# Pacing of the FFN lookup-table expansion across the slots of the attention pipeline

A Trainium2 kernel in Tile, reviewed for correctness before it was run.

## The reference

~~~python
import numpy as np
import jax
import jax.numpy as jnp
def _softmax(x, axis=-1):
    return jax.nn.softmax(x, axis=axis)
def _gelu(x):
    return jax.nn.gelu(x, approximate=True)
def _silu(x):
    return jax.nn.silu(x)
def _sigmoid(x):
    return jax.nn.sigmoid(x)
def _layernorm(x, axis=-1, eps=1e-05):
    m = jnp.mean(x, axis=axis, keepdims=True)
    v = jnp.var(x, axis=axis, keepdims=True)
    return (x - m) / jnp.sqrt(v + eps)
def _scatter_add(tgt, idx, src, axis=0):
    return tgt.at[idx].add(src)
def _segment_sum(src, seg, n):
    return jax.ops.segment_sum(src, seg, n)
kernel_name = 'mk_sandwich_d1_jaxref_r8_55a8c5'
def setup_inputs(seed: int=0):
    np.random.seed(seed)
    _w = jnp.asarray
    def _L0_attn_setup():
        import jax, jax.numpy as jnp
        import numpy as np
        B, S, HID = (2, 256, 256)
        NK, NV, DK, DV = (16, 32, 128, 128)
        KCONV, CHUNK, EPS = (4, 64, 1e-06)
        KEY_DIM = NK * DK
        VAL_DIM = NV * DV
        CONV_DIM = 2 * KEY_DIM + VAL_DIM
        def _forward(x, W_qkv, W_z, W_b, W_a, W_out, conv_w, dt_bias, A_log, norm_w):
            Bs, Ss, _ = x.shape
            mixed = jnp.einsum('bsh,ch->bsc', x, W_qkv)
            z = jnp.einsum('bsh,vh->bsv', x, W_z)
            b = jnp.einsum('bsh,nh->bsn', x, W_b)
            a = jnp.einsum('bsh,nh->bsn', x, W_a)
            xp = jnp.pad(mixed, ((0, 0), (KCONV - 1, 0), (0, 0)))
            conv = sum((xp[:, k:k + Ss, :] * conv_w[:, k] for k in range(KCONV)))
            mixed = jax.nn.silu(conv)
            q, k, v = jnp.split(mixed, [KEY_DIM, 2 * KEY_DIM], axis=-1)
            q = q.reshape(Bs, Ss, NK, DK)
            k = k.reshape(Bs, Ss, NK, DK)
            v = v.reshape(Bs, Ss, NV, DV)
            rep = NV // NK
            q = jnp.repeat(q, rep, axis=2)
            k = jnp.repeat(k, rep, axis=2)
            beta = jax.nn.sigmoid(b)
            g = -jnp.exp(A_log) * jax.nn.softplus(a + dt_bias)
            l2n = lambda t: t / jnp.maximum(jnp.linalg.norm(t, axis=-1, keepdims=True), 1e-12)
            q, k = (l2n(q), l2n(k))
            qT = jnp.swapaxes(q, 1, 2) * DK ** (-0.5)
            kT = jnp.swapaxes(k, 1, 2)
            vT = jnp.swapaxes(v, 1, 2)
            bT = jnp.swapaxes(beta, 1, 2)
            gT = jnp.swapaxes(g, 1, 2)
            N = Ss // CHUNK
            qc = qT.reshape(Bs, NV, N, CHUNK, DK)
            kc = kT.reshape(Bs, NV, N, CHUNK, DK)
            vc = vT.reshape(Bs, NV, N, CHUNK, DV)
            bc = bT.reshape(Bs, NV, N, CHUNK)
            gc = jnp.cumsum(gT.reshape(Bs, NV, N, CHUNK), axis=-1)
            v_beta = vc * bc[..., None]
            k_beta = kc * bc[..., None]
            tril = jnp.tril(jnp.ones((CHUNK, CHUNK), bool))
            strict = jnp.tril(jnp.ones((CHUNK, CHUNK), bool), -1)
            diff = gc[..., :, None] - gc[..., None, :]
            decay = jnp.exp(jnp.where(tril, diff, 0.0)) * tril
            A = -(jnp.einsum('bhnid,bhnjd->bhnij', k_beta, kc) * decay) * strict
            eye = jnp.eye(CHUNK, dtype=A.dtype)
            Tm = jax.scipy.linalg.solve_triangular(eye - A, jnp.broadcast_to(eye, A.shape), lower=True, unit_diagonal=True)
            u = jnp.einsum('bhnij,bhnjv->bhniv', Tm, v_beta)
            kcd = jnp.einsum('bhnij,bhnjd->bhnid', Tm, k_beta * jnp.exp(gc)[..., None])
            front = lambda t: jnp.moveaxis(t, 2, 0)
            xs = (front(qc), front(kc), front(u), front(kcd), front(decay), front(gc))
            S0 = jnp.zeros((Bs, NV, DK, DV), jnp.float32)
            def step(St, inp):
                q_i, k_i, u_i, kcd_i, dec_i, g_i = inp
                attn = jnp.einsum('bhid,bhjd->bhij', q_i, k_i) * dec_i
                v_new = u_i - jnp.einsum('bhid,bhdv->bhiv', kcd_i, St)
                inter = jnp.einsum('bhid,bhdv->bhiv', q_i * jnp.exp(g_i)[..., None], St)
                out_i = inter + jnp.einsum('bhij,bhjv->bhiv', attn, v_new)
                g_last = g_i[..., -1]
                St_new = St * jnp.exp(g_last)[..., None, None] + jnp.einsum('bhid,bhiv->bhdv', k_i * jnp.exp(g_last[..., None] - g_i)[..., None], v_new)
                return (St_new, out_i)
            _, outs = jax.lax.scan(step, S0, xs)
            core = jnp.moveaxis(outs, 0, 2).reshape(Bs, NV, Ss, DV)
            core = jnp.swapaxes(core, 1, 2)
            zr = z.reshape(Bs, Ss, NV, DV)
            var = jnp.mean(core * core, axis=-1, keepdims=True)
            normed = core * jax.lax.rsqrt(var + EPS) * norm_w * jax.nn.silu(zr)
            return jnp.einsum('bsv,hv->bsh', normed.reshape(Bs, Ss, VAL_DIM), W_out)
        key = jax.random.key(seed)
        ks = jax.random.split(key, 10)
        n = lambda k, shape, s: jax.random.normal(k, shape, jnp.float32) * s
        return {'x': n(ks[0], (B, S, HID), 1.0), 'W_qkv': n(ks[1], (CONV_DIM, HID), HID ** (-0.5)), 'W_z': n(ks[2], (VAL_DIM, HID), HID ** (-0.5)), 'W_b': n(ks[3], (NV, HID), HID ** (-0.5)), 'W_a': n(ks[4], (NV, HID), HID ** (-0.5)), 'W_out': n(ks[5], (HID, VAL_DIM), VAL_DIM ** (-0.5)), 'conv_w': n(ks[6], (CONV_DIM, KCONV), 0.5), 'dt_bias': n(ks[7], (NV,), 0.5), 'A_log': n(ks[8], (NV,), 0.5), 'norm_w': jnp.ones((DV,), jnp.float32)}
    _L0_attn_in = _L0_attn_setup()
    def _L0_ffn_setup():
        import jax, jax.numpy as jnp
        import numpy as np
        HIDDEN = 256
        INTER = 688
        LUT_SIZE = 16
        def _ghost_linear(x, idx, lut):
            w = lut[idx]
            return jnp.einsum('bsh,oh->bso', x, w)
        key = jax.random.key(seed)
        k_x, k_lut, k_g, k_u, k_d = jax.random.split(key, 5)
        x = jax.random.normal(k_x, (2, 512, HIDDEN), dtype=jnp.float32)
        lut = jax.random.normal(k_lut, (LUT_SIZE,), dtype=jnp.float32) * 0.02
        gate_idx = jax.random.randint(k_g, (INTER, HIDDEN), 0, LUT_SIZE, dtype=jnp.int32)
        up_idx = jax.random.randint(k_u, (INTER, HIDDEN), 0, LUT_SIZE, dtype=jnp.int32)
        down_idx = jax.random.randint(k_d, (HIDDEN, INTER), 0, LUT_SIZE, dtype=jnp.int32)
        return {'x': x, 'lut': lut, 'gate_idx': gate_idx, 'up_idx': up_idx, 'down_idx': down_idx}
    _L0_ffn_in = _L0_ffn_setup()
    _d = {'L0_attn_x': _L0_attn_in['x'], 'L0_attn_W_qkv': _L0_attn_in['W_qkv'], 'L0_attn_W_z': _L0_attn_in['W_z'], 'L0_attn_W_b': _L0_attn_in['W_b'], 'L0_attn_W_a': _L0_attn_in['W_a'], 'L0_attn_W_out': _L0_attn_in['W_out'], 'L0_attn_conv_w': _L0_attn_in['conv_w'], 'L0_attn_dt_bias': _L0_attn_in['dt_bias'], 'L0_attn_A_log': _L0_attn_in['A_log'], 'L0_attn_norm_w': _L0_attn_in['norm_w'], 'L0_ffn_lut': _L0_ffn_in['lut'], 'L0_ffn_gate_idx': _L0_ffn_in['gate_idx'], 'L0_ffn_up_idx': _L0_ffn_in['up_idx'], 'L0_ffn_down_idx': _L0_ffn_in['down_idx']}
    _x0 = _d['L0_attn_x']
    _d['L0_attn_x'] = jax.random.normal(jax.random.fold_in(jax.random.key(seed), 1), (4, 1024, 256), dtype=_x0.dtype)
    del _x0
    return _d
def reference(L0_attn_x, L0_attn_W_qkv, L0_attn_W_z, L0_attn_W_b, L0_attn_W_a, L0_attn_W_out, L0_attn_conv_w, L0_attn_dt_bias, L0_attn_A_log, L0_attn_norm_w, L0_ffn_lut, L0_ffn_gate_idx, L0_ffn_up_idx, L0_ffn_down_idx):
    def _L0_attn_ref(x, W_qkv, W_z, W_b, W_a, W_out, conv_w, dt_bias, A_log, norm_w):
        import jax, jax.numpy as jnp
        import numpy as np
        B, S, HID = (2, 256, 256)
        NK, NV, DK, DV = (16, 32, 128, 128)
        KCONV, CHUNK, EPS = (4, 64, 1e-06)
        KEY_DIM = NK * DK
        VAL_DIM = NV * DV
        CONV_DIM = 2 * KEY_DIM + VAL_DIM
        def _forward(x, W_qkv, W_z, W_b, W_a, W_out, conv_w, dt_bias, A_log, norm_w):
            Bs, Ss, _ = x.shape
            mixed = jnp.einsum('bsh,ch->bsc', x, W_qkv)
            z = jnp.einsum('bsh,vh->bsv', x, W_z)
            b = jnp.einsum('bsh,nh->bsn', x, W_b)
            a = jnp.einsum('bsh,nh->bsn', x, W_a)
            xp = jnp.pad(mixed, ((0, 0), (KCONV - 1, 0), (0, 0)))
            conv = sum((xp[:, k:k + Ss, :] * conv_w[:, k] for k in range(KCONV)))
            mixed = jax.nn.silu(conv)
            q, k, v = jnp.split(mixed, [KEY_DIM, 2 * KEY_DIM], axis=-1)
            q = q.reshape(Bs, Ss, NK, DK)
            k = k.reshape(Bs, Ss, NK, DK)
            v = v.reshape(Bs, Ss, NV, DV)
            rep = NV // NK
            q = jnp.repeat(q, rep, axis=2)
            k = jnp.repeat(k, rep, axis=2)
            beta = jax.nn.sigmoid(b)
            g = -jnp.exp(A_log) * jax.nn.softplus(a + dt_bias)
            l2n = lambda t: t / jnp.maximum(jnp.linalg.norm(t, axis=-1, keepdims=True), 1e-12)
            q, k = (l2n(q), l2n(k))
            qT = jnp.swapaxes(q, 1, 2) * DK ** (-0.5)
            kT = jnp.swapaxes(k, 1, 2)
            vT = jnp.swapaxes(v, 1, 2)
            bT = jnp.swapaxes(beta, 1, 2)
            gT = jnp.swapaxes(g, 1, 2)
            N = Ss // CHUNK
            qc = qT.reshape(Bs, NV, N, CHUNK, DK)
            kc = kT.reshape(Bs, NV, N, CHUNK, DK)
            vc = vT.reshape(Bs, NV, N, CHUNK, DV)
            bc = bT.reshape(Bs, NV, N, CHUNK)
            gc = jnp.cumsum(gT.reshape(Bs, NV, N, CHUNK), axis=-1)
            v_beta = vc * bc[..., None]
            k_beta = kc * bc[..., None]
            tril = jnp.tril(jnp.ones((CHUNK, CHUNK), bool))
            strict = jnp.tril(jnp.ones((CHUNK, CHUNK), bool), -1)
            diff = gc[..., :, None] - gc[..., None, :]
            decay = jnp.exp(jnp.where(tril, diff, 0.0)) * tril
            A = -(jnp.einsum('bhnid,bhnjd->bhnij', k_beta, kc) * decay) * strict
            eye = jnp.eye(CHUNK, dtype=A.dtype)
            Tm = jax.scipy.linalg.solve_triangular(eye - A, jnp.broadcast_to(eye, A.shape), lower=True, unit_diagonal=True)
            u = jnp.einsum('bhnij,bhnjv->bhniv', Tm, v_beta)
            kcd = jnp.einsum('bhnij,bhnjd->bhnid', Tm, k_beta * jnp.exp(gc)[..., None])
            front = lambda t: jnp.moveaxis(t, 2, 0)
            xs = (front(qc), front(kc), front(u), front(kcd), front(decay), front(gc))
            S0 = jnp.zeros((Bs, NV, DK, DV), jnp.float32)
            def step(St, inp):
                q_i, k_i, u_i, kcd_i, dec_i, g_i = inp
                attn = jnp.einsum('bhid,bhjd->bhij', q_i, k_i) * dec_i
                v_new = u_i - jnp.einsum('bhid,bhdv->bhiv', kcd_i, St)
                inter = jnp.einsum('bhid,bhdv->bhiv', q_i * jnp.exp(g_i)[..., None], St)
                out_i = inter + jnp.einsum('bhij,bhjv->bhiv', attn, v_new)
                g_last = g_i[..., -1]
                St_new = St * jnp.exp(g_last)[..., None, None] + jnp.einsum('bhid,bhiv->bhdv', k_i * jnp.exp(g_last[..., None] - g_i)[..., None], v_new)
                return (St_new, out_i)
            _, outs = jax.lax.scan(step, S0, xs)
            core = jnp.moveaxis(outs, 0, 2).reshape(Bs, NV, Ss, DV)
            core = jnp.swapaxes(core, 1, 2)
            zr = z.reshape(Bs, Ss, NV, DV)
            var = jnp.mean(core * core, axis=-1, keepdims=True)
            normed = core * jax.lax.rsqrt(var + EPS) * norm_w * jax.nn.silu(zr)
            return jnp.einsum('bsv,hv->bsh', normed.reshape(Bs, Ss, VAL_DIM), W_out)
        return _forward(x, W_qkv, W_z, W_b, W_a, W_out, conv_w, dt_bias, A_log, norm_w)
    def _L0_ffn_ref(x, lut, gate_idx, up_idx, down_idx):
        import jax, jax.numpy as jnp
        import numpy as np
        HIDDEN = 256
        INTER = 688
        LUT_SIZE = 16
        def _ghost_linear(x, idx, lut):
            w = lut[idx]
            return jnp.einsum('bsh,oh->bso', x, w)
        gate = _ghost_linear(x, gate_idx, lut)
        up = _ghost_linear(x, up_idx, lut)
        h = jax.nn.silu(gate) * up
        return _ghost_linear(h, down_idx, lut)
    x = L0_attn_x
    x = x + _layernorm(_L0_attn_ref(_layernorm(x, axis=-1), L0_attn_W_qkv, L0_attn_W_z, L0_attn_W_b, L0_attn_W_a, L0_attn_W_out, L0_attn_conv_w, L0_attn_dt_bias, L0_attn_A_log, L0_attn_norm_w), axis=-1)
    x = x + _layernorm(_L0_ffn_ref(_layernorm(x, axis=-1), L0_ffn_lut, L0_ffn_gate_idx, L0_ffn_up_idx, L0_ffn_down_idx), axis=-1)
    return x
_drawn_inputs = setup_inputs
def setup_inputs(seed=0):
    import zlib
    import numpy as np
    out = dict(_drawn_inputs(seed))
    spreads = {'L0_attn_norm_w': (1.0, 0.2)}
    factors = {}
    for name, (base, spread) in spreads.items():
        noise = np.random.default_rng([zlib.crc32(name.encode()), seed]).standard_normal(out[name].shape)
        drawn = base * np.exp(spread * noise) if base else spread * noise
        out[name] = jnp.asarray(drawn.astype(out[name].dtype))
    for name, factor in factors.items():
        out[name] = (out[name] * factor).astype(out[name].dtype)
    return out
~~~

## The kernel before

This version passed the check below.

Parts that the change does not touch are left out, as marked.

~~~python
from contextlib import ExitStack
from heapq import heapify, heappop, heappush
from itertools import chain
import concourse.bass as bass
import concourse.tile as tile
from concourse import mybir
from concourse._compat import with_exitstack
F32 = mybir.dt.float32
I32 = mybir.dt.int32
AF = mybir.ActivationFunctionType
ALU = mybir.AluOpType
P = 128
B, S, HID = 4, 1024, 256
NK, NV, D = 16, 32, 128
KCONV = 4
H = KCONV - 1
KEY, VAL = NK * D, NV * D
NT = B * S
NTILE = NT // P
KC = HID // P
HG = 4
NG = NV // HG
MG = HG // 2
C = 64
NPAIR = B // 2
NCH = S // C
BT = 2 * C
SB = 8
NSB = NTILE // SB
BS = 32
INTER, NLUT = 688, 16
LN_EPS, RMS_EPS, NRM2_MIN = 1e-5, 1e-6, 1e-24
LOG1P_SERIES = 1 / 64
BIG = 1e30
PIECE = 344
END = object()
OUT_LAG = 5
COMPUTE = {
# ... lines 39 to 43 left out
I_TILES = [(i, min(P, INTER - i)) for i in range(0, INTER, P)]
# ... lines 45 to 64 left out
):
    nc = tc.nc
    V, A, G_, T_ = nc.vector, nc.scalar, nc.gpsimd, nc.tensor
    const = ctx.enter_context(tc.tile_pool(name="const", bufs=1))
    big = ctx.enter_context(tc.tile_pool(name="big", bufs=1))
    dram = ctx.enter_context(tc.tile_pool(name="dram", bufs=1, space=bass.MemoryType.DRAM))
    psum = ctx.enter_context(tc.tile_pool(name="psum", bufs=4, space=bass.MemoryType.PSUM))
    psum2 = ctx.enter_context(tc.tile_pool(name="psum2", bufs=2, space=bass.MemoryType.PSUM))
    def bank(name):
        return psum.tile([P, 512], F32, tag="ps", name=name)
    def two_banks(name):
        return psum2.tile([P, 2, 512], F32, tag="pp", name=name)
    def filled(name, val, cols=P):
        t = const.tile([P, cols], F32, name=name)
# ... lines 79 to 93 left out
    triuc = const.tile([P, C], F32, name="triuc")
# ... lines 95 to 98 left out
    above = const.tile([P, C], F32, name="above")
    G_.tensor_scalar(above, triuc, -1.0, BIG, ALU.add, ALU.mult)
    cw = const.tile([P, (2 * KEY + VAL) // P, KCONV], F32, name="cw")
    nc.sync.dma_start(cw, convw)
    nw = const.tile([P, 1], F32, name="nw")
    nc.sync.dma_start(nw, normw)
    lutb = const.tile([P, NLUT], F32, name="lutb")
    nc.sync.dma_start(lutb, lut.to_broadcast([P, NLUT]))
    xnT = big.tile([P, KC, B, H + S], F32, name="xnT")
# ... lines 108 to 119 left out
    wgu_d = dram.tile([2, HID, INTER], F32, name="wgu_d")
    wd_d = dram.tile([INTER, HID], F32, name="wd_d")
    acc_d = dram.tile([NTILE, P, HID], F32, name="acc_d")
    DK = 6 * NTILE * HG
    dk_d = dram.tile([NG, P, DK], F32, name="dk_d")
    rows_d = dram.tile([NG, 2, NTILE * HG, C], F32, name="rows_d")
# ... lines 126 to 130 left out
    def layer_norm_stats(pool, src, n, tag):
        mv = pool.tile([P, n, 2], F32, tag=f"mv{tag}", name=f"mv{tag}")
        for i in range(n):
            st = pool.tile([P, 6], F32, tag=f"st{tag}", name=f"st{tag}")
            V.bn_stats(st, src(i))
            V.bn_aggr(mv[:, i, :], st)
        r = pool.tile([P, n], F32, tag=f"r{tag}", name=f"r{tag}")
# ... lines 138 to 142 left out
    def transposed(dst, srcs):
        for kc in range(KC):
# ... lines 145 to 147 left out
            to = dst(kc)
            A.copy(to, pt if len(to.shape) == 2 else pt.rearrange("p (n b t) -> p n b t", n=2, b=B))
    with tc.tile_pool(name="pre", bufs=2) as pre, tc.tile_pool(name="gates", bufs=1) as gp:
        wb = gp.tile([P, KC, 2 * NV], F32, name="wb")
        nc.sync.dma_start(wb, wba.rearrange("(c p) n -> p c n", p=P))
        dtr = gp.tile([P, NV], F32, name="dtr")
        nc.sync.dma_start(dtr, dtb.to_broadcast([P, NV]))
        nea = gp.tile([P, NV], F32, name="nea")
        nc.sync.dma_start(nea, alog.to_broadcast([P, NV]))
        ba = gp.tile([P, 2 * NG, NTILE, HG], F32, name="ba")
        sel = []
        for ab in range(2):
            rows = gp.tile([P, P], F32, name=f"sel{ab}")
# ... lines 161 to 163 left out
        for s in range(NSB):
            xt = pre.tile([P, SB, HID], F32, name="xt")
# ... lines 166 to 184 left out
        GW = NTILE * HG
# ... lines 186 to 188 left out
        beta, y, u, w, d, l = (gp.tile([P, NG * GW], F32, name=f"gate{i}") for i in range(6))
# ... lines 190 to 212 left out
        dk = gp.tile([P, NG, DK], F32, name="dk")
        V.tensor_copy(dk[:, :, 3 * GW : 4 * GW], beta.rearrange("p (g x) -> p g x", g=NG))
        for gs in range(0, NG, 4):
# ... lines 216 to 234 left out
            rows = pre.tile([P, 4, P], F32, tag="rows", name="rows")
# ... lines 236 to 240 left out
    def lut_pieces(pool):
# ... lines 242 to 249 left out
        for src, dst, n, cols in jobs:
            ix = pool.tile([P, PIECE], I32, tag="lx", name="lx")
            w = pool.tile([P, PIECE], F32, tag="lw", name="lw")
            nc.sync.dma_start(ix[:n, :cols], src)
            for e in range(NLUT):
                t = pool.tile([P, PIECE], F32, tag="lt", name="lt") if e else None
                o = t if e else w
                G_.tensor_scalar(
                    o[:n, :cols], ix[:n, :cols], float(e), lutb[:n, e : e + 1], ALU.is_equal, ALU.mult
# ... lines 259 to 263 left out
    with ExitStack() as main:
        w1 = main.enter_context(tc.tile_pool(name="w1", bufs=1))
        w2 = main.enter_context(tc.tile_pool(name="w2", bufs=2))
        sc = main.enter_context(tc.tile_pool(name="sc", bufs=1))
        sd = main.enter_context(tc.tile_pool(name="sd", bufs=5, space=bass.MemoryType.DRAM))
        pieces = lut_pieces(sc)
        def t4(name, bufs=1):
            return sc.tile([P, HG, P], F32, tag=name, name=name, bufs=bufs)
# ... lines 272 to 274 left out
        NZ = 3
        zeroed = {}
        for name in ("ue", "ae"):
            zeroed[name] = [w1.tile(h4, F32, tag=f"{name}{i}", name=name) for i in range(NZ)]
            for t in zeroed[name]:
                G_.memset(t, 0.0)
        NQ = SB * HG * 2 // 4
        pads = [w1.tile([P, NQ, P], F32, tag=f"pad{i}", name="pad") for i in range(2)]
        for t in pads:
            G_.memset(t, 0.0)
        states = [w1.tile([P, 2, HG, P], F32, tag=f"S{p}", name="S") for p in range(NPAIR)]
        wsrc = wqkv.rearrange("(c p) (n i) -> p c n i", p=P, i=P)
        w_qk, w_v, w_z, w_o, dks = {}, {}, {}, {}, {}
        def load_qk(g):
            wq = w1.tile([P, KC, 2 * MG, P], F32, tag="wq", name="wq")
# ... lines 290 to 293 left out
            dk = w2.tile([P, DK], F32, tag="dkm", name="dkm")
# ... lines 295 to 299 left out
        def load_v(g):
            wv = w1.tile([P, KC, HG, P], F32, tag="wv", name="wv")
# ... lines 302 to 305 left out
        def load_z(g):
            rows = slice(g * HG * P, (g + 1) * HG * P)
            wzs = w1.tile([P, KC, HG * P], F32, tag="wzs", name="wzs")
            nc.sync.dma_start(wzs, wz[:, rows].rearrange("(c p) n -> p c n", p=P))
            w_z[g] = wzs
        def load_o(g):
            rows = slice(g * HG * P, (g + 1) * HG * P)
            wo = w1.tile([P, HG, HID], F32, tag="wo", name="wo")
# ... lines 314 to 324 left out
        def channel(k, blk, n, far):
            last = k.last and blk == 1
            if n < 2 * MG:
                m, j = divmod(n, 2)
                if n == 0:
                    k.qk[blk] = [
                        w1.tile([P, 2, NPAIR, 2, 2, C], F32, tag=f"qk{i}", name=f"qk{i}", bufs=2)
                        for i in range(MG)
                    ]
                    if blk == 0:
                        k.qkd = sd.tile([SB, P, MG, 2, 2 * C], F32, tag="qkd", name="qkd")
                    if k.g not in w_qk:
                        load_qk(k.g)
                wt = w_qk[k.g][:, :, MG * j + m, :]
                ch = (NK if j else 0) + MG * k.g + m
                dst = k.qk[blk][m][:, :, :, 1 - j, :, :]
            else:
                h = n - 2 * MG
                if h == 0:
                    k.vt[blk] = [
                        w1.tile([P, 512], F32, tag="vt", name="vt", bufs=2 * HG) for _ in range(HG)
# ... lines 346 to 367 left out
            cv = sc.tile([P, B, BT], F32, tag="cv", name="cv", bufs=3)
# ... lines 369 to 375 left out
            else:
                for i in reversed(range(H)):
                    t = w1.tile([P, 512], F32, tag="vt", name="tap", bufs=2 * HG).rearrange("p (b t) -> p b t", b=B)
# ... lines 379 to 387 left out
        def norms(k, blk):
            if blk == 0:
                k.n2 = w2.tile([P, SB, MG, 2], F32, tag="n2", name="n2", bufs=5)
                k.cc = w2.tile([P, SB, HG], F32, tag="cc", name="cc", bufs=5)
                k.ncd = w2.tile([P, SB, HG], F32, tag="ncd", name="ncd", bufs=5)
                k.ms = w2.tile([P, SB, HG], F32, tag="ms", name="ms", bufs=5)
                k.ltd = sd.tile([P, SB, HG, C], F32, tag="ltd", name="ltd")
                k.atd = sd.tile([P, SB, HG, C], F32, tag="atd", name="atd")
                k.vd, k.vtd = (sd.tile([P, BS, BS], F32, tag=f"vd{i}", name="vd") for i in range(2))
                k.nd = sd.tile([P, NQ, BS], F32, tag="nd", name="nd")
            us = slice(4 * blk, 4 * blk + 4)
            squares = []
            for m in range(MG):
                for j in range(2):
                    src = k.qk[blk][m][:, :, :, j, :, :].rearrange("p n q a t -> p (n q) (a t)")
                    sq = sc.tile([P, 4, P], F32, tag="sq", name="sq", bufs=4)
# ... lines 404 to 415 left out
            nT = sc.tile([P, 4, P], F32, tag="sq", name="nT", bufs=4)
# ... lines 417 to 427 left out
            rk = w2.tile([P, 4, MG], F32, tag="rk", name="rk")
# ... lines 429 to 439 left out
        def roots(k):
            k.nnk = w2.tile([P, SB, MG], F32, tag="nnk", name="nnk", bufs=5)
# ... lines 442 to 444 left out
        def scores(k, blk):
# ... lines 446 to 448 left out
            for u0 in us:
                th = (k.t0 + u0) * HG
                dc = sc.tile(sh, F32, tag="dc", name="dc", bufs=2)
# ... lines 452 to 468 left out
            for n, (u0, dc) in enumerate(zip(us, dcs)):
# ... lines 470 to 484 left out
                for name, j, dst in (("lT", 0, k.ltd), ("aT", 1, k.atd)):
                    o = sc.tile(sh, F32, tag=name, name=name)
# ... lines 487 to 493 left out
        def invert(k):
            lb = sc.tile([P, BS, BS], F32, tag="lb", name="lb")
# ... lines 496 to 499 left out
            v = sc.tile([P, BS, BS], F32, tag="v", name="v")
# ... lines 501 to 503 left out
            for j in range(BS - 1):
                w = BS - 1 - j
                sh = [P, j + 1, w]
                t = sc.tile([P, BS * BS // 4], F32, tag="rank1", name="rank1", bufs=2)
# ... lines 508 to 514 left out
        def build(k):
            pad1, pad2 = pads
            mt = sc.tile([P, NQ, BS], F32, tag="mt", name="mt")
# ... lines 518 to 543 left out
            m1 = sc.tile([P, NQ, BS], F32, tag="m1", name="m1")
# ... lines 545 to 557 left out
            nb = sc.tile([P, NQ, BS], F32, tag="mt", name="nb")
            A.activation(nb, ps.rearrange("p (w i) -> p w i", i=BS), AF.Copy, scale=-1.0)
            nc.sync.dma_start(k.nd, nb)
        def expand(k, u):
            at = (supers.index(k) * SB + u) % NZ
            ue, ae = (zeroed[name][at] for name in ("ue", "ae"))
            for q in range(4):
                rows = slice(q * BS, (q + 1) * BS)
                src = k.vd[q * BS + u * HG : q * BS + (u + 1) * HG, :, :]
                nc.sync.dma_start(ue[rows, :, rows], src.rearrange("h c i -> c h i"))
            for ab in range(2):
                a0 = ab * C
                lo, hi = slice(a0, a0 + BS), slice(a0 + BS, a0 + C)
                hb, w = divmod(u * HG, NQ)
                q = slice((2 * ab + hb) * BS, (2 * ab + hb + 1) * BS)
                nc.sync.dma_start(ue[lo, :, hi], k.nd[q, w : w + HG, :])
                half = slice(a0, a0 + C)
                nc.sync.dma_start(ae[half, :, half], k.atd[half, u, :, :])
            k.exp[u] = ue, ae
            qku = sc.tile([P, MG, 2, 2, C], F32, tag="qku", name="qku", bufs=2)
            nc.sync.dma_start(qku.rearrange("p m j a t -> p m j (a t)"), k.qkd[u])
            k.qku[u] = qku
        def step(k, u):
            blk, un = divmod(u, 4)
            n, p = divmod(un, 2)
            ti = k.t0 + u
            ex, _, _, _, el = dks[k.g]
            first = k.first and u < 2
            last = k.last and u >= SB - 2
            S_ = states[p]
            qk, vt = k.qku.pop(u), k.vt[blk]
            pv = bank("pv")
            for h in range(HG):
                T_.transpose(as4(pv)[:, h, :], vt[h][:, un * P : (un + 1) * P], ident)
            x0 = t4("x0")
            for m in range(MG):
                two = slice(2 * m, 2 * m + 2)
                A.activation(x0[:, two, :], as4(pv)[:, two, :], AF.Copy, scale=k.nnk[:, u, m : m + 1])
            yield
            if not first:
                got = []
                for j in range(2):
                    ps = bank("pkqs")
                    for m in range(MG):
                        two = slice(2 * m, 2 * m + 2)
                        for ab in range(2):
                            T_.matmul(
                                as4(ps)[ab * C : (ab + 1) * C, two, :],
                                lhsT=qk[:, m, j, ab, :],
                                rhs=S_[:, ab, two, :],
                                start=True,
                                stop=True,
                            )
                    got.append(ps)
                qs = t4("qs")
                for h in range(HG):
                    e = ex[:, ti, h : h + 1]
                    V.scalar_tensor_tensor(x0[:, h, :], as4(got[0])[:, h, :], e, x0[:, h, :], ALU.mult, ALU.add)
                    A.activation(qs[:, h, :], as4(got[1])[:, h, :], AF.Copy, scale=e)
            yield
            ue, ae = k.exp.pop(u)
            def applied(w, src, name):
                ps = bank(name)
                for h in range(HG):
                    T_.matmul(as4(ps)[:, h, :], lhsT=w[:, h, :], rhs=src[:, h, :], start=True, stop=True)
                return ps
            px = applied(ue, x0, "px")
            xs = t4("xs")
            A.activation(xs, as4(px), AF.Copy, scale=-1.0)
            if not last:
                yg = t4("yg")
                V.tensor_tensor(yg, as4(px), bc(k.ncd[:, u, :].unsqueeze(2), h4), ALU.mult)
                pk = bank("pk")
                for m in range(MG):
                    T_.transpose(as4(pk)[:, m, :], qk[:, m, 0].rearrange("p a t -> p (a t)"), ident)
                kt = sc.tile([P, MG, P], F32, tag="kt", name="kt")
                A.copy(kt, as4(pk)[:, :MG, :])
                if not first:
                    flat = S_.rearrange("p a h d -> p (a h) d")
                    decay = el[:, ti].rearrange("p a h -> p (a h)").unsqueeze(2)
                    G_.tensor_tensor(flat, flat, bc(decay, [P, 2 * HG, P]), ALU.mult)
            yield
            po = applied(ae, xs, "po")
            core = t4("core", OUT_LAG)
            if first:
                V.tensor_copy(core, as4(po))
            else:
                V.tensor_tensor(core, as4(po), qs, ALU.add)
            k.cores[u] = core
            yield
            junk = sc.tile([P, P], F32, tag="junk", name="junk")
            for h in range(HG):
                A.activation(junk, core[:, h, :], AF.Square, accum_out=k.ms[:, u, h : h + 1])
            yield
            if not last:
                pu = two_banks("pu")
                for m in range(MG):
                    two = slice(2 * m, 2 * m + 2)
                    for ab in range(2):
                        half = slice(ab * C, (ab + 1) * C)
                        T_.matmul(
                            as4(pu[:, ab])[:, two, :], lhsT=kt[half, m, :], rhs=yg[half, two, :], start=True, stop=True
                        )
                yield 2
                state = S_.rearrange("p a h d -> p (a h d)")
                if first:
                    V.tensor_copy(state, pu.rearrange("p a n -> p (a n)"))
                else:
                    V.tensor_tensor(state, pu.rearrange("p a n -> p (a n)"), state, ALU.add)
        def rms(k, blk):
            us = slice(4 * blk, 4 * blk + 4)
            rr = w2.tile([P, 4, HG], F32, tag="rr", name="rr", bufs=3)
            eq = w2.tile([P, 4, MG], F32, tag="eq", name="eq")
            V.tensor_scalar_mul(eq, k.n2[:, us, :, 1], RMS_EPS * D)
            V.scalar_tensor_tensor(
                rr.rearrange("p c (m h) -> p (c m) h", h=2),
                k.ms[:, us, :].rearrange("p c (m h) -> p (c m) h", h=2),
                1.0 / D,
                bc(eq.rearrange("p c m -> p (c m)").unsqueeze(2), [P, 4 * MG, 2]),
                ALU.mult,
                ALU.add,
            )
            V.reciprocal(rr, rr)
            yield
            A.activation(rr, rr, AF.Sqrt)
            k.rr[blk] = rr
            yield
        def project_out(k, u):
            end = k.last and u == SB - 1 and k.g + 1 < NG
            wzs = w_z[k.g]
            ti = k.t0 + u
            ac = sc.tile([P, HID], F32, tag="ac", name="ac", bufs=3)
            if k.g:
                nc.sync.dma_start(ac, acc_d[ti])
            pz = bank("pz")
            by_rows(pz, lambda kc: wzs[:, kc, :], ti)
            if end:
                load_z(k.g + 1)
            zs = t4("zs")
            A.activation(zs, as4(pz), AF.Silu)
            yield 1
            G_.tensor_tensor(zs, zs, bc(k.rr[u // 4][:, u % 4, :].unsqueeze(2), h4), ALU.mult)
            yield 1
            G_.tensor_tensor(zs, zs, k.cores.pop(u), ALU.mult)
            yield
            pt = bank("pto")
            for h in range(HG):
                T_.transpose(as4(pt)[:, h, :], zs[:, h, :], ident)
            oT = t4("oT")
            A.copy(oT, as4(pt))
            yield
            wo = w_o[k.g]
            pp = bank("pout")
            for h in range(HG):
                T_.matmul(pp[:, :HID], lhsT=oT[:, h, :], rhs=wo[:, h, :], start=h == 0, stop=h == HG - 1)
            yield 1
            if k.g == 0:
                V.tensor_copy(ac, pp[:, :HID])
            else:
                V.tensor_add(ac, ac, pp[:, :HID])
            nc.sync.dma_start(acc_d[ti], ac)
            if end:
                load_o(k.g + 1)
        def drain(*gens):
            for gen in gens:
                for _ in gen:
                    pass
        place, due, count = 0, [], 0
        def resume(gen):
            nonlocal count
            wait = next(gen, None)
            if wait:
                heappush(due, (place + wait, count, gen))
                count += 1
        def go(gen):
            nonlocal place
            late = [entry for entry in due if entry[2] is gen]
            while late:
                due.remove(late[0])
                heapify(due)
                resume(gen)
                late = [entry for entry in due if entry[2] is gen]
            if gen is not None:
                resume(gen)
            place += 1
            while due and due[0][0] <= place:
                resume(heappop(due)[2])
        load_qk(0)
        load_v(0)
        load_z(0)
        load_o(0)
        older, gated, started = None, None, {}
        def work(kind, n, *args):
            if not 0 <= n < len(supers):
                return None
            key = (kind, n, *args)
            if key not in started:
                started[key] = kind(supers[n], *args)
            return started[key]
        LQ = 2 * SB + 5
        LV = SB // 2
        SLOTS = [
            "A v1 O3 s v1 N0 v1 T n J O4 N1 v2 Z B n N2 U n s",
            "A O3 N0 T J O4 N1 v2 r Z B N2 q s U",
            "A v1 O3 v1 N0 v2 T J O4 N1 v2 Z s B N2 n U",
            "b A O3 N0 T J O4 N1 Z s B N2 U b",
            "v1 A b O3 s v1 N0 v1 T n J O4 N1 v2 Z B n N2 U n s",
            "A O3 N0 T J O4 N1 v2 r Z B N2 q s U",
            "A v1 O3 v1 N0 v1 T J O4 N1 v2 Z s B N2 n U",
            "A v1 O3 v1 N0 v2 T J O4 N1 v2 Z s B N2 U",
        ]
        NU = NTILE // 4
        row2 = [P, 2, HID]
        def raw(tag, bufs, shape=h4):
            return w1_or_sc[tag].tile(shape, F32, tag=tag, name=tag, bufs=bufs)
        w1_or_sc = {t: sc for t in ("sq", "dc", "lT", "aT", "cv", "x0", "core")}
        w1_or_sc.update({t: w1 for t in ("qk0", "qk1", "vt")})
        ffn = {}
        def begin_ffn():
            flat = lambda t: t.rearrange("p " + " ".join("abcde"[: len(t.shape) - 1]) + " -> p (" + " ".join("abcde"[: len(t.shape) - 1]) + ")")
            rows = lambda t: flat(t).rearrange("p (i d) -> p i d", d=HID)
            wide = [P, 2, HG, C]
            xs_ = [raw("sq", 4) for _ in range(4)] + [raw("dc", 2, wide) for _ in range(2)]
            xs_ += [raw("lT", 1, wide), raw("aT", 1, wide)]
            ffn["x"] = [rows(t) for t in xs_]
            block = [P, 2, NPAIR, 2, 2, C]
            ab_ = [flat(raw("qk1", 2, block)) for _ in range(2)]
            ffn["a"] = [rows(t[:, 512 * i : 512 * (i + 1)]) for t in ab_ for i in range(2)]
            wd = [flat(raw("qk0", 2, block)).rearrange("p (n d) -> p n d", d=HID) for _ in range(2)]
            ffn["wd"] = wd
            for n, (r, k) in enumerate(I_TILES):
                nc.sync.dma_start(wd[n // 4][:k, n % 4, :], wd_d[r : r + k, :])
        def weights_ffn():
            ffn["wgu"] = [
                t.rearrange("p w i -> p (w i)")[:, : KC * INTER].rearrange("p (c i) -> p c i", c=KC) for t in pads
            ]
            for n in range(2):
                nc.sync.dma_start(ffn["wgu"][n], wgu_d[n].rearrange("(c p) i -> p c i", p=P))
        def last_ffn():
            flat = lambda t: t.rearrange("p " + " ".join("abcde"[: len(t.shape) - 1]) + " -> p (" + " ".join("abcde"[: len(t.shape) - 1]) + ")")
            hs = [raw("vt", 2 * HG, [P, 512]) for _ in range(2 * HG)] + [flat(raw("cv", 3, [P, B, BT])) for _ in range(3)]
            ffn["h"] = hs + [flat(raw("x0", 1))]
            ffn["y"] = [flat(raw("core", OUT_LAG)).rearrange("p (i d) -> p i d", d=HID) for _ in range(4)]
        def rows2(name, v, ring):
            pair = [ffn[name][(2 * v + i) % (2 * ring)] for i in range(2)]
            return pair, [pair[i // 2][:, i % 2, :] for i in range(4)]
        def chunk_rows(t, n, ab):
            return t.rearrange("(p b t) d -> b t p d", p=NPAIR, b=2)[ab, n * C : (n + 1) * C]
        def fetch(v):
            xt, _ = rows2("x", v, 4)
            acb, _ = rows2("a", v, 2)
            for i in range(2):
                for ab in range(2):
                    nc.sync.dma_start(xt[i][ab * C : (ab + 1) * C], chunk_rows(x, 2 * v + i, ab))
                at = 4 * v + 2 * i
                nc.sync.dma_start(acb[i], acc_d[at : at + 2].rearrange("t p d -> p t d"))
        def prepared(v):
            fetch(v)
            yield
            _, xt = rows2("x", v, 4)
            _, acb = rows2("a", v, 2)
            mv, r = layer_norm_stats(w2, lambda i: acb[i], 4, "b")
            yield
            for i in range(4):
                normed_to(acb[i], acb[i], mv, r, i)
                G_.tensor_add(xt[i], xt[i], acb[i])
            yield
            mv, r = layer_norm_stats(w2, lambda i: xt[i], 4, "c")
            yield
            for i in range(4):
                normed_to(acb[i], xt[i], mv, r, i)
            yield
            at = H + v * BT
            for kc in range(KC):
                pt = bank("pt")
                for i in range(4):
                    T_.transpose(pt[:, i * P : (i + 1) * P], acb[i][:, kc * P : (kc + 1) * P], ident)
                A.copy(xnT[:, kc, :, at : at + BT], pt.rearrange("p (b t) -> p b t", b=B))
            yield
        def gate_up(v):
            at = H + v * BT
            for n, (i0, k) in enumerate(I_TILES):
                pgu = two_banks("pgu")
                for j in range(2):
                    for kc in range(KC):
                        T_.matmul(
                            pgu[:k, j, :],
                            lhsT=ffn["wgu"][j][:, kc, i0 : i0 + k],
                            rhs=xnT[:, kc, :, at : at + BT],
                            start=kc == 0,
                            stop=kc == KC - 1,
                        )
                hT = ffn["h"][v % 2 * len(I_TILES) + n]
                A.activation(hT[:k], pgu[:k, 0, :], AF.Silu)
                V.tensor_mul(hT[:k], hT[:k], pgu[:k, 1, :])
                yield
        def down(v, i):
            _, y = rows2("y", v, 2)
            py = bank("py")
            for n, (_, k) in enumerate(I_TILES):
                T_.matmul(
                    py[:, :HID],
                    lhsT=ffn["h"][v % 2 * len(I_TILES) + n][:k, i * P : (i + 1) * P],
                    rhs=ffn["wd"][n // 4][:k, n % 4, :],
                    start=n == 0,
                    stop=n == len(I_TILES) - 1,
                )
            A.copy(y[i], py[:, :HID])
        def ended(v, tiles):
            _, y = rows2("y", v, 2)
            xp, xt = rows2("x", v, 4)
            mv, r = layer_norm_stats(w2, lambda i: y[tiles[i]], len(tiles), f"d{len(tiles)}")
            yield
            for n, i in enumerate(tiles):
                normed_to(y[i], y[i], mv, r, n)
                G_.tensor_add(xt[i], xt[i], y[i])
                if i % 2:
                    for ab in range(2):
                        nc.sync.dma_start(chunk_rows(out, 2 * v + i // 2, ab), xp[i // 2][ab * C : (ab + 1) * C])
            yield
        def early_ffn():
            begin_ffn()
            gens = [prepared(v) for v in range(2)]
            for gen in gens:
                next(gen)
            yield
            for gen in gens:
                while next(gen, END) is not END:
                    yield
            gens = [prepared(v) for v in range(2, 4)]
            weights_ffn()
            for gen in gens:
                next(gen)
            yield
            for two in range(5):
                for gen in gens:
                    next(gen, None)
                yield
        EARLY = len(supers) * SB - 16
        early = early_ffn()
        units = [(k, u) for k in supers for u in range(SB)]
        with tc.manual_schedule(engines=COMPUTE):
            for s in range(-LQ, len(units)):
                n, i = divmod(s, SB)
                nq, iq = divmod(s + LQ, SB)
                nv, iv = divmod(s + LV, SB)
                gens = {}
                newer = step(*units[s]) if s >= 0 else None
                for c in "01234":
                    gens["N" + c], gens["O" + c] = newer, older
                gens["J"] = older
                gens["T"] = gens["U"] = gated
                gated = project_out(*units[s - OUT_LAG]) if s >= OUT_LAG else None
                gens["Z"] = gated
                if 0 <= nv < len(supers):
                    gens["A"] = channel(supers[nv], iv // 4, 2 * MG + iv % 4, 2)
                if nq < len(supers):
                    gens["B"] = channel(supers[nq], iq // 4, iq % 4, 0 if s < -LV and iq % 2 else 1)
                inv = work(invert, nq - 1 if iq >= 4 else nq - 2)
                made = work(build, nq - 2)
                root = [work(rms, *divmod(s // 4 - 1, 2))] + ([work(roots, n + 1)] if i == 4 else [])
                ahead = units[s + 1] if 0 <= s + 1 < len(units) else None
                if ahead and ahead[1]:
                    expand(*ahead)
                for name in SLOTS[iq].split():
                    c = name[0]
                    if c == "v":
                        for _ in range(int(name[1:]) if inv else 0):
                            next(inv, None)
                        continue
                    block = 2 * nq + iq // 4 - (iq % 4 != 2 or c == "s")
                    if c in "rq":
                        for gen in filter(None, root[: 1 if c == "r" else 2]):
                            resume(gen)
                        continue
                    if c == "n":
                        gen = work(norms, *divmod(block, 2))
                    elif c == "s":
                        gen = work(scores, *divmod(block, 2))
                    elif c == "b":
                        gen = made
                    else:
                        gen = gens.get(name)
                    go(gen)
                    if name == "O4":
                        if s >= 0:
                            next(pieces, None)
                        if ahead and not ahead[1]:
                            expand(*ahead)
                if inv and iq == 2:
                    drain(inv)
                older = newer
                if s >= EARLY:
                    next(early, None)
            drain(older)
            drain(rms(supers[-1], 1))
            drain(*(gen for _, _, gen in sorted(due)))
            drain(early)
            last_ffn()
            rest = [gated] + [project_out(*unit) for unit in units[len(units) - OUT_LAG :]]
            part = gate_up(0)
            while rest or part:
                for gen in rest[:2]:
                    if next(gen, END) is END:
                        rest.remove(gen)
                if part and next(part, END) is END:
                    part = None
            for v in range(NU):
                nxt = gate_up(v + 1) if v + 1 < NU else None
                side = [ended(v - 1, range(4))] if v else []
                if 4 <= v + 2 < NU:
                    side.append(prepared(v + 2))
                    next(side[-1])
                side = chain(*side)
                if nxt:
                    next(nxt)
                for i in range(4):
                    down(v, i)
                    next(side, None)
                    if not nxt:
                        drain(ended(v, [i]))
                while nxt and next(nxt, END) is not END:
                    next(side, None)
                drain(side)
def kernel(
    L0_attn_x,
    L0_attn_W_qkv,
    L0_attn_W_z,
    L0_attn_W_b,
    L0_attn_W_a,
    L0_attn_W_out,
    L0_attn_conv_w,
    L0_attn_dt_bias,
    L0_attn_A_log,
    L0_attn_norm_w,
    L0_ffn_lut,
    L0_ffn_gate_idx,
    L0_ffn_up_idx,
    L0_ffn_down_idx,
):
    import numpy as np
    import concourse.bacc as bacc
    from concourse.bass_utils import run_bass_kernel_spmd
    a = np.asarray
    ins = {
        "x": a(L0_attn_x).reshape(NT, HID),
        "wqkv": a(L0_attn_W_qkv).T,
        "wz": a(L0_attn_W_z).T,
        "wba": np.concatenate([a(L0_attn_W_b), a(L0_attn_W_a)], 0).T,
        "wout": a(L0_attn_W_out).T,
        "convw": a(L0_attn_conv_w).reshape(-1, P, KCONV).transpose(1, 0, 2),
        "dtb": a(L0_attn_dt_bias).reshape(1, NV),
        "alog": a(L0_attn_A_log).reshape(1, NV),
        "normw": a(L0_attn_norm_w).reshape(D, 1),
        "lut": a(L0_ffn_lut).reshape(1, NLUT),
        "gidx": a(L0_ffn_gate_idx).T,
        "uidx": a(L0_ffn_up_idx).T,
        "didx": a(L0_ffn_down_idx).T,
    }
    nc = bacc.Bacc("TRN2", target_bir_lowering=False, num_devices=1)
    arrays, args = {}, []
    for name, v in ins.items():
        v = np.ascontiguousarray(v)
        arrays[f"in_{name}"] = v
        args.append(
            nc.dram_tensor(f"in_{name}", v.shape, mybir.dt.from_np(v.dtype), kind="ExternalInput").ap()
        )
    args.append(nc.dram_tensor("out_y", (NT, HID), F32, kind="ExternalOutput").ap())
    with tile.TileContext(nc) as tc:
        delta_net_ffn_kernel(tc, *args)
    r = run_bass_kernel_spmd(nc, [arrays], core_ids=[0])
    return r.results[0]["out_y"].reshape(B, S, HID)
~~~

## The change

The FFN weights are expanded from the 16-entry table on GpSimd in small pieces, hidden under the attention steps. The change replaces one piece per step with a per-slot count, `PIECES = 1, 0, 1, 3, 1, 0, 1, 0`, indexed by `iq`. Slots that already carry inversion or other work give up pieces, and the slot without `v` work takes three. The aim is an even load over the eight slots at seven pieces per super-block.

~~~diff
--- before.py
+++ after.py
@@ -754,8 +754,9 @@
             if key not in started:
                 started[key] = kind(supers[n], *args)
             return started[key]
         LQ = 2 * SB + 5
+        PIECES = 1, 0, 1, 3, 1, 0, 1, 0
         LV = SB // 2
         SLOTS = [
             "A v1 O3 s v1 N0 v1 T n J O4 N1 v2 Z B n N2 U n s",
             "A O3 N0 T J O4 N1 v2 r Z B N2 q s U",
@@ -939,9 +940,9 @@
                     else:
                         gen = gens.get(name)
                     go(gen)
                     if name == "O4":
-                        if s >= 0:
+                        for _ in range(PIECES[iq] if s >= 0 else 0):
                             next(pieces, None)
                         if ahead and not ahead[1]:
                             expand(*ahead)
                 if inv and iq == 2:
~~~

## The check

The check is the build for the chip, then a run in the instruction-level simulator with its race detector on. The run must end, and the outputs must be finite and agree with the reference within bounds. The ways it can end:

A. it passes
B. a data race: two accesses to the same memory (SBUF, PSUM or DRAM) that nothing orders, a PSUM bank conflict among them
C. a semaphore race: a wait that different increments can meet, or an increment or clear that is not ordered with a wait and can change what the wait sees
D. deadlock or hang: instructions wait on each other for ever, whether the build finds the cycle, the simulator stops, or the run times out
E. NaN or inf turns up in an output or on the way
F. wrong values: finite, but they differ from the reference by more than the check allows
G. a read of memory that was never written or still holds another tile's data, or an access out of bounds
H. the build refuses the kernel: no space, an operand or instruction that the hardware rules do not allow, or a check of the builder such as low-precision accumulation
I. the chip stops the program with an error

## The review, before the run

The change moves no instruction's operands. It moves when `lut_pieces` advances relative to everything else in program order, so the main risk is a consumer of `wgu_d` or `wd_d` being traced before its producer.

**Pieces needed.** `gidx` and `uidx` are [256, 688]. With P = 128 rows and PIECE = 344 columns they give 4 jobs each. `didx` follows `I_TILES`, which has 6 row tiles, the last with 48 rows. That makes 14 jobs. Each runs `for e in range(NLUT)` with 16 entries. The end of the generator is not shown. The omitted lines 259 to 263 fit a closing parenthesis, `if e:`, the add, a `yield` and the store of `w`. One yield per entry gives 14 × 16 = 224 yields, and the last store needs resume number 225. If the yield sits under `if e:`, there are 210 yields and the last store needs resume 211.

**Pieces supplied.** NSB = 4 and NG = 8 give 32 supers and 256 units. Before, one resume per step reached 225 at s = 224. Now the tuple sums to 7, so 256 steps give 32 × 7 = 224 resumes in all. That equals the yield count but is one short of the final store. Nothing shown drains `pieces` afterwards.

**First consumer.** `EARLY = len(supers) * SB - 16` is 240. At s = 240 the first `next(early, None)` runs `begin_ffn`, which loads every row tile: `nc.sync.dma_start(wd[n // 4][:k, n % 4, :], wd_d[r : r + k, :])`. Steps 0 to 239 are 30 full cycles, or 210 resumes. At s = 240, `iq = (240 + 21) % 8 = 5` and `PIECES[5]` is 0. So 210 resumes have happened where 225 are needed. With the down jobs last, job 14 is only two entries in, and `wd_d[640:688]` has no store in front of the load. Even the 15-yield layout is one resume short.

Tile orders accesses by the order in which they are traced. It cannot make this load wait for a store that is traced later or never.

**Second consumer.** `weights_ffn` is reached on the twelfth resume of `early`, at s = 251. The count is then 217 + 0 + 1 + 0 + 1 = 219. If the gate and up jobs came last instead, `wgu_d` would be incomplete at its load.

**Consequence.** The load reads 48 DRAM rows that were never written, which the simulator holds as NaN. If they reached `wd`, `down` would use them as `rhs` for n = 5, so every `py` would be contaminated.

**Checked and found safe**
- Bursts of three: `lx`, `lw` and `lt` are written and read by GpSimd and sync DMAs in traced order. A job boundary inside a burst waits for the store of `w` and the next index load, with no cycle.
- A late store into `wd_d` would be ordered after the earlier load as a write after a read, so this is not a race.
- `PIECES[iq]`: `iq` comes from `divmod(s + LQ, SB)`, so it lies in 0 to 7 and the tuple has 8 entries.
- O4 appears exactly once in every `SLOTS` string, so each step makes one lookup. `expand(*ahead)` stays outside the new loop.
- An exhausted generator is harmless because `next(pieces, None)` has a default.
- No PSUM bank, state tile, shape or dtype changes. The piece arithmetic and its order within a job are the same.

**What would save it.** One yield per whole job would finish all 14 in 16 steps. That would put 31 GpSimd instructions in one step and up to 93 in slot 3, and a distribution over all 32 supers would have little purpose. The match of 7 × 32 with 14 × 16 points to one yield per entry.

The place that deserves the least trust is the resume count at s = 240 against the `wd_d` loads in `begin_ffn`. The first wrong event is a read of unwritten DRAM. The simulator may report it as a NaN.

Chances: A 13%, B 2%, C 1%, D 2%, E 28%, F 4%, G 47%, H 2%, I 1%.

Forecast: G.

## The result

The version produced NaN or inf.

~~~text
NonfiniteError: wd_d_98 has 12288 nan elements, 100%
~~~

## The repair

A later version passed the same check. Against the failing version:

~~~diff
--- before.py
+++ after.py
@@ -749,19 +749,19 @@
         older, gated, started = None, None, {}
         def work(kind, n, *args):
             if not 0 <= n < len(supers):
                 return None
             key = (kind, n, *args)
             if key not in started:
                 started[key] = kind(supers[n], *args)
             return started[key]
         LQ = 2 * SB + 5
-        PIECES = 1, 0, 1, 3, 1, 0, 1, 0
+        PIECES = 1, 0, 1, 4, 1, 0, 1, 0
         LV = SB // 2
         SLOTS = [
             "A v1 O3 s v1 N0 v1 T n J O4 N1 v2 Z B n N2 U n s",
             "A O3 N0 T J O4 N1 v2 r Z B N2 q s U",
             "A v1 O3 v1 N0 v2 T J O4 N1 v2 Z s B N2 n U",
             "b A O3 N0 T J O4 N1 Z s B N2 U b",
             "v1 A b O3 s v1 N0 v1 T n J O4 N1 v2 Z B n N2 U n s",
             "A O3 N0 T J O4 N1 v2 r Z B N2 q s U",
             "A v1 O3 v1 N0 v1 T J O4 N1 v2 Z s B N2 n U",
~~~

## Why

**The fault.** The line `PIECES = 1, 0, 1, 3, 1, 0, 1, 0` sums to 7. The line `for _ in range(PIECES[iq] if s >= 0 else 0):` therefore advances `pieces` seven times in eight steps, where the old code advanced it eight times. The consumer stays where it was, at `EARLY = len(supers) * SB - 16`, which is 32 × 8 − 16 = 240.

**Count at the consumer.** Steps 0 to 239 are 30 whole cycles of `iq`, so they give 30 × 7 = 210 resumes. At s = 240, `iq` is (240 + 21) mod 8 = 5, and `PIECES[5]` is 0. The same step then makes the first `next(early, None)`, which runs `begin_ffn`. That traces `nc.sync.dma_start(wd[n // 4][:k, n % 4, :], wd_d[r : r + k, :])` for all six entries of `I_TILES`.

**Work to be done.** By the shapes there are 14 jobs: four for the gate table, four for the up table and six for the down table. Suppose a job yields Y times and stores after its last yield. Job 13 is stored at resume 13Y + 1 and job 14 at resume 14Y + 1. At 210 resumes, 13 jobs stored and one missing requires Y to be 15 or 16. With 16 the store of job 14 needs resume 225, but all 256 steps give only 224, so it is never traced. With 15 it needs resume 211, which comes at s = 241, one step after the load.

**The message.** `wd_d_98 has 12288 nan elements, 100%` names the source. The last row tile has 688 − 640 = 48 rows of 256 columns, which is 12288 elements. The other down tiles are 128 × 256 = 32768. So the flagged access is the whole of `wd_d[640:688]`, and none of it had been written. The simulator fills memory that was never written with NaN. Tile can order the load only after stores already traced, and this one was traced later or not at all.

**The repair.** The 3 becomes a 4, so the sum is 8 again. By s = 239 there are 240 resumes, above both 211 and 225. Resume 225 falls at s = 225: 28 cycles end at s = 223 with 224 resumes, s = 224 has `iq` 5 and adds none, and s = 225 has `iq` 6 and adds one. The last store is thus traced at least 15 steps before the load. This is a cure: the store now stands before the load in program order, and Tile can order the two. The tuple, the inner loop and the uneven spread stay and are not at fault. The repair changes nothing else. The gate and up tables, loaded later by `weights_ffn`, are also complete by then.

**Not settled.** The body of `lut_pieces` is partly left out, so the choice between 15 and 16 yields, and with it "late" or "never", stays open. The job order, with the down table last, is inferred from the size in the message. A `drain(pieces)` before `begin_ffn` would guard the load whatever the pacing; not run.

## On a chip

Yes, by the code: the load of `wd_d[640:688]` has no earlier store to wait for, so it would take whatever DRAM holds there, and `down` uses those rows as weights for every output row. On a chip the result would depend on those bytes, so wrong finite values are as possible as NaN; what that memory would hold is not shown.

## The review in hindsight

The review named the cause and the place. It counted 210 resumes by s = 240, saw `PIECES[5]` is 0, and picked out `wd_d[640:688]`, whose 48 × 256 elements are the 12288 of the message. The step that decided it was comparing the running count at the first consumer with the need of 225 or 211, not only the total over all steps.

It chose another letter, G at 47% against E at 28%. Its closing words, "The first wrong event is a read of unwritten DRAM. The simulator may report it as a NaN.", fit the result. What went wrong is the weight put on the two letters: it took the read itself as the likelier form of failure.

Nothing in the code makes this read out of bounds or aims it at another tile's bytes. `wd_d` is one tile in the `bufs=1` DRAM pool and, by the inferred job order, its other rows had been written. The bytes of `wd_d`, a float32 DRAM tile, that were never written hold NaN in the simulator, so the visible symptom here is a non-finite value at the load.

## What to carry to other kernels

When a change alters how often a generator is advanced, count its resumes up to the step where its first consumer is traced, and compare that with the resumes the last store needs. A total over the whole loop is not enough, and here even that total falls one short if a job yields 16 times. Tile orders a load only after stores already traced, so a store traced later or never leaves the load reading unwritten memory. In this run the read of the unwritten part of a tile showed up as NaN.
